# A change to a kernel

A Trainium2 kernel in raw Bass. Each change is traced through the code before it is run; then its result is given, and at the end why.

## The inputs

The reference program's inputs, by name, type and shape:

~~~text
L0_attn_x: float32 [8, 512, 128]
L0_attn_w_qkv: float32 [128, 384]
L0_attn_w_out: float32 [128, 128]
L0_attn_b_out: float32 [128]
L0_attn_mask_logits: float32 [5]
L0_ffn_Wr: float32 [8, 128]
L0_ffn_br: float32 [8]
L0_ffn_W1: float32 [8, 512, 128]
L0_ffn_b1: float32 [8, 512]
L0_ffn_W2: float32 [8, 128, 512]
L0_ffn_b2: float32 [8, 128]
L0_ffn_gamma: float32 [128]
L0_ffn_beta: float32 [128]
~~~

## The kernel

This version passes the check below. Parts that the changes do not touch are left out, as marked.

~~~python
from contextlib import ExitStack
import numpy as np
import concourse.bass as bass
from concourse import mybir
from concourse.alu_op_type import AluOpType as ALU
ACT = mybir.ActivationFunctionType
F32 = mybir.dt.float32
F32R = mybir.dt.float32r
BF16 = mybir.dt.bfloat16
I32 = mybir.dt.int32
U32 = mybir.dt.uint32
X = mybir.AxisListType.X
NB = 8
SCALE = 1.0 / np.sqrt(8.0)
EPS = 1e-5
# ... lines 16 to 30 stand in the diff
REGION = [512 * (hi - lo) for lo, hi in GROUPS]
ALL_TILES = sum(TILES)
UNITS = 4 * ALL_TILES
GROUP_OF = [0] * 6 + [1] * 2
# ... lines 35 to 45 stand in the diff
    def wait_ge(self, sem, n):
        if n > self.passed.get(id(sem), 0):
            self.engine.wait_ge(sem, n)
            self.passed[id(sem)] = n
def batch_at(G, offset):
    b, rest = divmod(G - offset, HS)
    return b if rest == 0 and 0 <= b < NB else None
def group_at(G, offset):
    n, rest = divmod(G - offset, 8)
    return n if rest == 0 and 0 <= n < 4 * NB else None
# ... lines 56 to 62 left out
def ring_order():
    uses = []
    for G in TICKS:
# ... lines 66 to 68 left out
        for name, at in (("q", T_Q), ("k", T_K), ("v", T_V)):
# ... lines 70 to 76 left out
        if batch_at(G, T_RANK) is not None:
            uses.append(("rank", batch_at(G, T_RANK)))
        if tile_at(G, T_XT) is not None:
            uses.append(("x", tile_at(G, T_XT)))
# ... lines 81 to 86 stand in the diff
                  basis, center, ident_c, tri_c, ids_c, base_c, trash_c, spare_c, table_c, out):
    with ExitStack() as ctx:
        def sb(name, shape, dt=F32):
            return ctx.enter_context(nc.sbuf_tensor(name, shape, dt))
        def psum(name, shape):
            return ctx.enter_context(nc.psum_tensor(name, shape, F32))
        def sem(name):
            return ctx.enter_context(nc.semaphore(name))
        def sems(name, n):
            return [sem(f"{name}{i}") for i in range(n)]
        def dram(name, shape, dt=F32):
            return nc.dram_tensor(name, shape, dt, kind="Internal").ap()
        pe, act, dve, pool, sp = nc.tensor, nc.scalar, nc.vector, nc.gpsimd, nc.sync
# ... lines 100 to 118 stand in the diff
        s_oh, s_ids, s_pos, s_base, s_tab = sem("s_oh"), sem("s_ids"), sem("s_pos"), sem("s_base"), sem("s_tab")
        s_xh, s_xl, s_at, s_h, s_relu, s_hh, s_y, s_ye, s_z = (
            sem(f"s_{n}") for n in ("xh", "xl", "at", "h", "relu", "hh", "y", "ye", "z"))
        s_hl = [sem("s_hl_dve"), sem("s_hl_pool")]
        s_f, s_nrm, s_x1b, s_gam, s_f2, s_fin = (
            sem(f"s_{n}") for n in ("f", "nrm", "x1b", "gam", "f2", "fin"))
        s_cbn, s_cmv, s_sd, s_crs, s_nm = (sems(f"s_{n}", 2) for n in ("cbn", "cmv", "sd", "crs", "nm"))
        psS = [psum(f"psS{i}", [128, 2, 512]) for i in range(2)]
        psT = [psum(f"psT{i}", [128, 512]) for i in range(3)]
        psO = psum("psO", [128, 512])
        ident = sb("ident", [128, 128])
        CW = sb("CW", [128, 136])
# ... lines 131 to 135 left out
        ga, be = sb("ga", [128, 128]), sb("be", [128, 128])
        brs = sb("brs", [128, 8])
        ml = sb("ml", [128, 8])
        epsb = sb("epsb", [128, 1])
        tri, ones = sb("tri", [128, 128], BF16), sb("ones", [128, 128], BF16)
        IDS = sb("IDS", [128, 8, 2, 4], I32)
        base0, base = sb("base0", [128, 2, 8]), sb("base", [128, 2, 8])
        TC = sb("TC", [128, 8 + 64 + 19 + 8])
        fill = sb("fill", [128, 4, ROW])
        QK = [sb(f"QK{i}", [128, 2, 2048], F32R) for i in range(2)]
        P = sb("P", [128, 12, 512])
        X1 = sb("X1", [128, 8, 4, 128])
        W = [sb(f"W{i}", [128, 2048], F32R) for i in range(WB)]
        BT = [sb(f"BT{i}", [128, 5]) for i in range(WB)]
        rw = sb("rw", [128, 2, 1024])
        V = [sb(f"V{i}", [128, 4, 16, 16]) for i in range(2)]
        xTs = [sb(f"xTs{i}", [128, 512]) for i in range(4)]
# ... lines 153 to 160 stand in the diff
        R = [sb(f"R{i}", [128, 4, 136]) for i in range(2)]
        STG = [sb(f"STG{i}", [128, 2, 4, ROW]) for i in range(2)]
# ... lines 163 to 175 left out
        tcmp, tsum = sb("tcmp", [128, 19, 8]), sb("tsum", [128, 4, 19])
# ... lines 177 to 184 stand in the diff
        qk0 = QK[0][:].rearrange("p a b -> p (a b)")
        qk1 = QK[1][:].rearrange("p a b -> p (a b)")
        xh = [qk0[:, 512 * i:512 * i + 512] for i in range(2)]
        xl = [qk0[:, 1024 + 512 * i:1024 + 512 * i + 512] for i in range(2)]
        hH = [qk0[:, 2048 + 512 * i:2048 + 512 * i + 512] for i in range(4)]
        hL = [qk1[:, 512 * i:512 * i + 512] for i in range(4)]
# ... lines 191 to 203 stand in the diff
        xs = [dram(f"xs{i}", (8 * REGION[i] + 512 * SPARE[i], ROW)) for i in range(2)]
        yd = dram("yd", (2 * 4096 + 512 * ALL_TILES, 128))
        out_v = out.rearrange("b (t p) d -> b p t d", p=128)
        yd_v = yd[0:8192, :].rearrange("(b t p c) d -> b p t c d", t=4, p=128, c=2)
# ... lines 208 to 210 left out
        def over(ap):
# ... lines 212 to 218 stand in the diff
            count = {"q": 2 * n + 1, "k": 2 * n + 2, "rank": n + 2, "z": 4 * n + 4}.get(name, n + 1)
            return freed_by[name], count
        def bank(name, n):
            return psT[PLACE[name, n] % 3]
        def h_bank(n):
            return (psS[0][:, 0, :], psS[0][:, 1, :], psS[1][:, 0, :])[n % 3]
# ... lines 225 to 231 stand in the diff
            o = Once(sp)
            sp.dma_start(bs[:, 0:640], basis).then_inc(d_first, 16)
            sp.dma_start(wqk_t, wqkvT).then_inc(d_first, 16)
# ... lines 235 to 248 left out
            sp.dma_start(base0[:].rearrange("p g e -> p (g e)"), rows(base_c)).then_inc(d_rest, 16)
            sp.dma_start(TC[:], rows(table_c)).then_inc(d_rest, 16)
            sp.dma_start(fill[:].rearrange("p a b -> p (a b)"), trash_c).then_inc(d_rest, 16)
# ... lines 252 to 262 stand in the diff
                if b:
                    if b >= 4:
                        o.wait_ge(s_xtb, b - 3)
                    sp.dma_start(xTs[b % 4][:], xT[:, 512 * b:512 * b + 512]).then_inc(d_x[b % 4], 16)
                for w, at in ((0, T_Q), (1, T_K)):
# ... lines 268 to 275 left out
                    hi, lo = qhi[:, w, :], qlo[:, w, :]
# ... lines 277 to 279 left out
                for half, at in ((0, T_K), (1, T_HALF)):
                    b = batch_at(G, at)
                    if b is None:
# ... lines 283 to 289 stand in the diff
                    for j in range(4):
# ... lines 291 to 312 stand in the diff
                        sp.dma_start(rw[:, e % 2, 0:512], w1T[:, 512 * e + 1024:512 * e + 1536]
# ... lines 314 to 321 stand in the diff
                    sp.dma_start(dst.rearrange("e (p r) c -> p e (r c)", r=4),
                                 fill[:].rearrange("p a b -> p (a b)").unsqueeze(1).to_broadcast([128, 8, 4 * ROW])
                                 ).then_inc(d_fill, 16)
                n = group_at(G, T_OE)
                if n is not None:
# ... lines 327 to 334 stand in the diff
                    o.wait_ge(d_ow[0], 32 * (b + 1))
                    o.wait_ge(d_ow[1], 32 * (b + 1))
                    if b:
# ... lines 338 to 352 stand in the diff
                i = tile_at(G, T_LOAD)
                if i is not None:
                    k = 0 if i < TILES[0] else 1
                    n = i - k * TILES[0]
                    if n == 0:
                        o.wait_ge(s_tab, 2 * (k + 1))
                        lo, hi = GROUPS[k]
                        for c in range(2):
                            o.wait_ge(d_send[c], 64 * hi)
                        o.wait_ge(d_fill, 16 * (2 + hi))
                    if i == 0:
                        o.wait_ge(d_ws, 128)
# ... lines 365 to 371 stand in the diff
                    if i >= WB:
                        o.wait_ge(s_y, 4 * (i - WB) + 4)
                        o.wait_ge(s_ye, i - WB + 1)
                    sp.dma_start(W[i % WB][:].bitcast(F32),
# ... lines 376 to 392 stand in the diff
            o = Once(pe)
            def take(name, n):
                v = PLACE[name, n]
# ... lines 396 to 404 left out
            for G in TICKS:
# ... lines 406 to 412 left out
                if u is not None:
# ... lines 414 to 416 left out
                    if u >= 2:
                        o.wait_ge(s_max, u - 1)
                    q, k = QK[b % 2][:, 0, 512 * g + 128 * t:512 * g + 128 * t + 128], QK[b % 2][:, 1, 512 * g:512 * g + 512]
                if v is not None:
# ... lines 421 to 428 stand in the diff
                        r = slice(32 * j, 32 * j + 24)
                        pe.matmul(psS[u % 2][:, j % 2, :], q[r], k[r], start=True, stop=True).then_inc(s_s, 1)
# ... lines 431 to 454 left out
                if b is not None:
                    o.wait_ge(d_v, 16)
                    ps = take("v", b)
                    for t in range(4):
                        mm = pe.matmul(ps[:, 128 * t:128 * t + 128], xTs[b % 4][:, 128 * t:128 * t + 128], wvs[:],
                                       start=True, stop=True)
# ... lines 461 to 470 stand in the diff
                        o.wait_ge(s_on, b + 1)
                        o.wait_ge(s_xtb, b + 1)
                        ps = take("out", 2 * b + half)
# ... lines 474 to 479 left out
                if b is not None:
                    o.wait_ge(s_tri, 1)
                    o.wait_ge(s_one, 2 * b + 2)
                    ps = take("rank", b)
                    pe.matmul(ps[:, 0:40], tri[:], m01[b % 2][:], start=True, stop=False)
                    for s in range(1, 5):
                        mm = pe.matmul(ps[:, 8 * s:40], ones[:], m01[b % 2][:, 0:40 - 8 * s], start=False, stop=s == 4)
                    mm.then_inc(p_rank, 1)
# ... lines 488 to 493 stand in the diff
                    mm.then_inc(p_x, 1)
                n = G - T_B
# ... lines 496 to 505 left out
                    pe.matmul(h_bank(n), wh, xh[i % 2], start=False, stop=True).then_inc(s_h, 1)
                n = G - T_B - D_Y
                if 0 <= n < UNITS:
                    i, c = divmod(n, 4)
                    o.wait_ge(*lows(n))
                    if c == 0:
                        o.wait_ge(s_oe, 4 * NB)
                        if i >= 2:
                            o.wait_ge(s_ye, i - 1)
                    wh = W[i % WB][:, 1024 + 128 * c:1024 + 128 * c + 128]
# ... lines 516 to 526 left out
        def scalar_program():
            o = Once(act)
            o.wait_ge(d_first, 48)
            act.activation(ml[:, 0:5], ml[:, 0:5], ACT.Exp, scale=-1.0).then_inc(s_sig, 1)
            o.wait_ge(s_fold, 2)
# ... lines 532 to 543 stand in the diff
                        o.wait_ge(s_pv, u // 2 - 2)
# ... lines 545 to 550 stand in the diff
                        o.wait_ge(p_qk, 2 * b + w + 1)
                        if b:
# ... lines 553 to 558 stand in the diff
                    act.copy(woX[:], psS[1][:, 0, 0:136]).then_inc(s_set, 1)
                n = group_at(G, T_OE)
# ... lines 561 to 604 left out
                if 0 <= n < UNITS:
                    i, c = divmod(n, 4)
                    o.wait_ge(s_h, n + 1)
                    if n < 3:
                        o.wait_ge(s_wlo, 16)
                    else:
                        o.wait_ge(*lows(n - 3))
                    act.activation(hF[n % 3], h_bank(n), ACT.Relu, bias=BT[i % WB][:, c:c + 1]).then_inc(s_relu, 1)
# ... lines 613 to 641 stand in the diff
            o.wait_ge(s_sig, 2)
            dve.reciprocal(ml[:, 0:5], ml[:, 0:5]).then_inc(s_sig, 1)
            o.wait_ge(s_sig, 3)
            o.wait_ge(d_first, 48)
            dve.tensor_scalar(cm, bs[:, 0:128], ml[:, 0:1], None, ALU.mult).then_inc(s_cm, 1)
            for f in range(1, 5):
                o.wait_ge(s_cm, f)
                dve.scalar_tensor_tensor(out=cm, in0=bs[:, 128 * f:128 * f + 128], scalar=ml[:, f:f + 1], in1=cm,
                                         op0=ALU.mult, op1=ALU.add).then_inc(s_cm, 1)
            for G in TICKS:
                u = step_at(G, 0)
# ... lines 653 to 661 stand in the diff
                        o.wait_ge(s_qhi, 2 * b + w + 1)
                        if b:
                            o.wait_ge(d_qw[(b - 1) % 2], 96 * ((b - 1) // 2 + 1))
# ... lines 665 to 671 stand in the diff
                b = batch_at(G, T_LN)
                if b is not None:
                    o.wait_ge(s_r, 2 * b + 2)
# ... lines 675 to 726 left out
                    dve.tensor_tensor(pos[:], bank("rank", b)[:, 0:32].rearrange("p (t e) -> p t e", t=4),
                                      over_t(base[:, k, :], 8), ALU.add).then_inc(s_pos, 1)
                    o.wait_ge(s_pos, 5 * b + 1)
                    dve.tensor_tensor(base[:, k, :], bank("rank", b)[:, 32:40], base[:, k, :], ALU.add).then_inc(s_base, 1)
# ... lines 731 to 741 left out
                i = tile_at(G, T_XT)
                if i is not None:
# ... lines 744 to 752 stand in the diff
                if 0 <= n < UNITS:
                    o.wait_ge(s_relu, n + 1)
                    if n >= 4:
                        o.wait_ge(s_y, n - 3)
                    dve.tensor_copy(hH[n % 4], hF[n % 3]).then_inc(s_hh, 1)
# ... lines 758 to 793 stand in the diff
            lo, hi = GROUPS[k]
# ... lines 795 to 825 left out
            dve.scalar_tensor_tensor(out=tab[k][:, 1, 0:nt_k], in0=tsum[:, 1, 0:nt_k], scalar=512.0,
                                     in1=tsum[:, 0, 0:nt_k], op0=ALU.mult, op1=ALU.add).then_inc(s_tab, 1)
        s_tcount = sem("s_tcount")
        def gpsimd_program():
# ... lines 830 to 836 stand in the diff
            for i in range(2):
# ... lines 838 to 866 stand in the diff
# ... lines 867 to 869 left out
                    pool.tensor_scalar(xTb[:], xTs[b % 4][:], bo[:, 0:1], None, ALU.add).then_inc(s_xtb, 1)
# ... lines 871 to 877 stand in the diff
                    pool.tensor_tensor(On[:], Oc[:], Dr[:], ALU.mult).then_inc(s_on, 1)
                b = next((batch_at(G, T_NEWT + k) for k in range(3) if batch_at(G, T_NEWT + k) is not None), None)
# ... lines 880 to 917 left out
                for q in range(4):
                    b = batch_at(G, T_SEND + q)
                    if b is not None:
# ... lines 921 to 925 left out
                        o.wait_ge(d_fill, 16 * (3 + b))
                        for c in range(2):
                            pool.indirect_dma_start(
                                xs[k], bass.IndirectOffsetOnAxis(posi[b % 2][:, c, q:q + 1], 0),
                                STG[b % 2][:, c, q, :], None).then_inc(d_send[b % 2], 16)
                n = G - T_B
                if 0 <= n < UNITS and low_on_pool(n):
                    o.wait_ge(s_hh, n + 1)
                    pool.tensor_tensor(hL[n % 4], hF[n % 3], hH[n % 4], ALU.subtract).then_inc(s_hl[1], 1)
                i = tile_at(G, T_ZT)
                if i is not None:
                    o.wait_ge(s_at, i + 1)
# ... lines 938 to 956 stand in the diff
# ... lines 957 to 975 left out
    spare = (8192 + 4 * p[:, None] + np.arange(4)).astype(np.int32)
    base = np.array([[REGION[g] * e for e in range(8)] for g in range(2)], np.float32)
# ... lines 978 to 980 left out
    tri = (p[:, None] < p[None, :]).astype(np.float32)
# ... lines 982 to 1016 left out
~~~

## The check

Each version is built for the chip and then run in the instruction-level simulator with its race detector on. The run must end, and the outputs must be finite and agree with the reference within bounds. A version can fail by a data race, a semaphore race, a deadlock, NaN or inf, wrong values, a read of memory that it has not written, or a refusal by the build. The simulator fills memory that was never written with NaN and refuses most reads of bytes that still belong to an earlier tile.

## Change 1, to the kernel above

~~~diff
--- before.py
+++ after.py
@@ -16,15 +16,15 @@
 MAGIC = 0x5F3759DF
 HS = 32
 STEPS = HS * NB
-LAG = 19
-T_XIN, T_Q, T_K, T_HALF, T_V, T_MX = -18, -14, -13, 3, 5, 9
+LAG = 15
+T_XIN, T_Q, T_K, T_HALF, T_V, T_MX = -18, -14, -13, 3, 5, 11
 T_PV = LAG + 3
 T_OE = T_PV + 7
-T_OL, T_REC, T_XB = T_OE + 26, T_OE + 28, 60
-T_NORM, T_OUT, T_LN = 64, 66, 69
-T_NEWT, T_X1, T_ROUTE, T_GAP, T_W, T_ONE = 70, 75, 76, 77, 78, 78
-T_RANK, T_STAGE, T_SEND = 80, 79, 84
-T_TABLE = T_SEND + 5
+T_OL, T_REC, T_RB, T_XB = T_OE + 28, T_OE + 32, T_OE + 35, 60
+T_NORM, T_OUT, T_LN = 67, 69, 73
+T_NEWT, T_X1, T_ROUTE, T_GAP, T_W, T_ONE = 75, 79, 82, 83, 85, 85
+T_STAGE, T_RANK, T_SEND = 86, 88, 91
+T_TABLE = T_SEND + 7
 GROUPS = ((0, 6), (6, 8))
 TILES = [(2 * 512 * (hi - lo) + 8 * 511) // 512 for lo, hi in GROUPS]
 SPARE = [n - 2 * (hi - lo) for n, (lo, hi) in zip(TILES, GROUPS)]
@@ -35,11 +35,14 @@
 ROW = 132
 T_B = STEPS + T_PV - 1
 D_Y = 3
-T_XT, T_LOAD, T_YE, T_ZT = -3, -6, 4 + D_Y, 5 + D_Y
-C_AT = [T_B + 4 * (TILES[0] - 1) + T_ZT + 5 + 7 * k for k in range(6)] + [
+T_XT, T_LOAD, T_YE, T_ZT = -3, -8, 4 + D_Y, 5 + D_Y
+C_AT = [T_B + 4 * (TILES[0] - 1) + T_ZT + 5 + 5 * k for k in range(6)] + [
     T_B + 4 * (ALL_TILES - 1) + T_ZT + 4 + 3 * k for k in range(2)]
+C_STAGES = ("load", "sum", "beta", "sd0", "rs0", "norm0", "gamma", "bn1", "sd1", "rs1", "norm1", "store")
+C_APART = [dict(zip(C_STAGES, at)) for at in ((0, 4, 5, 6, 8, 10, 12, 15, 17, 19, 21, 23),
+                                              (0, 2, 2, 3, 3, 4, 5, 6, 7, 7, 8, 10))]
 G_END = C_AT[7] + 14
-XB, WB = 5, 3
+XB, WB, ZB, AB = 6, 4, 3, 6
 class Once:
     def __init__(self, engine):
         self.engine, self.passed = engine, {}
@@ -81,6 +84,8 @@
         if tile_at(G, T_ZT) is not None:
             uses.append(("z", tile_at(G, T_ZT)))
     return uses
+def final_at(G, stage):
+    return [b for b in range(NB) if G == C_AT[b] + C_APART[b // 6][stage]]
 USES = ring_order()
 PLACE = {use: n for n, use in enumerate(USES)}
 def build_program(nc, x, xT, wqkvT, wv, w_outT, b_out, mlog, wrT, br, w1T, w2T, biasT, gamma, beta,
@@ -100,19 +105,19 @@
         d_first, d_v, d_out_w, d_rest, d_id = (sem(f"d_{n}") for n in ("first", "v", "out_w", "rest", "id"))
         d_raw, d_ws = sems("d_raw", 2), sem("d_ws")
         d_x = sems("d_x", 4)
-        d_qw, d_q0, d_q1, d_mw, d_ow, d_ol, d_dl, d_rw, d_rl = (
-            sems(f"d_{n}", 2) for n in ("qw", "q0", "q1", "mw", "ow", "ol", "dl", "rw", "rl"))
-        d_mr = sems("d_mr", 2)
+        d_qw, d_q0, d_q1, d_ow, d_ol, d_dl, d_rw, d_rl = (
+            sems(f"d_{n}", 2) for n in ("qw", "q0", "q1", "ow", "ol", "dl", "rw", "rl"))
         d_fill, d_send = sem("d_fill"), sems("d_send", 2)
-        d_w, d_xb, d_yd = sems("d_w", WB), sems("d_xb", XB), sems("d_yd", 3)
+        d_w, d_xb, d_yd = sems("d_w", WB), sems("d_xb", XB), sems("d_yd", ZB)
         d_yc, d_fin = sems("d_yc", 3), sems("d_fin", 2)
-        s_ones, s_eps, s_tri, s_zero, s_sig, s_cm, s_fold, s_set, s_whi, s_wlo = (
-            sem(f"s_{n}") for n in ("ones", "eps", "tri", "zero", "sig", "cm", "fold", "set", "whi", "wlo"))
+        s_ones, s_eps, s_idr, s_tri, s_zero, s_sig, s_cm, s_fold, s_set, s_whi, s_wlo = (
+            sem(f"s_{n}") for n in ("ones", "eps", "idr", "tri", "zero", "sig", "cm", "fold", "set", "whi", "wlo"))
+        s_clear = sems("s_clear", 2)
         p_qk, p_v, p_mx, p_out, p_rank, p_x, p_z = (
             sem(f"p_{n}") for n in ("qk", "v", "mx", "out", "rank", "x", "z"))
         s_s, s_max, s_t, s_exp, s_pv, s_oe = (sem(f"s_{n}") for n in ("s", "max", "t", "exp", "pv", "oe"))
-        s_qhi, s_qlo, s_vs, s_neg, s_mhi, s_mlo, s_rec, s_xtb, s_on, s_r = (
-            sem(f"s_{n}") for n in ("qhi", "qlo", "vs", "neg", "mhi", "mlo", "rec", "xtb", "on", "r"))
+        s_qhi, s_qlo, s_vs, s_qt, s_mhi, s_mlo, s_rec, s_xtb, s_on, s_r = (
+            sem(f"s_{n}") for n in ("qhi", "qlo", "vs", "qt", "mhi", "mlo", "rec", "xtb", "on", "r"))
         s_bn, s_mv, s_rs, s_x1, s_stg, s_lg, s_top, s_idx, s_idf, s_one, s_gap, s_gexp, s_den, s_wa = (
             sem(f"s_{n}") for n in ("bn", "mv", "rs", "x1", "stg", "lg", "top", "idx", "idf", "one", "gap",
                                     "gexp", "den", "wa"))
@@ -153,8 +158,9 @@
         xTb = sb("xTb", [128, 512])
         qhi, qlo = sb("qhi", [128, 2, 512], F32R), sb("qlo", [128, 2, 512], F32R)
         mx = [sb(f"mx{i}", [128, 16]) for i in range(3)]
-        neg = [sb(f"neg{i}", [16, 128]) for i in range(2)]
-        mh = [sb(f"mh{i}", [16, 2, 128], F32R) for i in range(2)]
+        M = [sb(f"M{i}", [128, 4, 128], F32R) for i in range(2)]
+        QT = [sb(f"QT{i}", [128, 512], F32R) for i in range(3)]
+        identR = sb("identR", [128, 128], F32R)
         Oe = sb("Oe", [128, 2, 512])
         Oc, Dr, On = (sb(n, [128, 512]) for n in ("Oc", "Dr", "On"))
         Dc, Rc = sb("Dc", [128, 64]), sb("Rc", [128, 64])
@@ -177,8 +183,8 @@
         tab = [sb(f"tab{i}", [128, 2, 19], I32) for i in range(2)]
         XT = [sb(f"XT{i}", [128, 4, ROW]) for i in range(XB)]
         spare = sb("spare", [128, 4], I32)
-        at_row = [sb(f"at_row{i}", [128, 4], I32) for i in range(4)]
-        zt = [sb(f"zt{i}", [128, 4, 128]) for i in range(3)]
+        at_row = [sb(f"at_row{i}", [128, 4], I32) for i in range(AB)]
+        zt = [sb(f"zt{i}", [128, 4, 128]) for i in range(ZB)]
         cst = [sb(f"cst{i}", [128, 4, 6]) for i in range(2)]
         cmv = [sb(f"cmv{i}", [128, 4, 2]) for i in range(2)]
         csd, crs, cnm = ([sb(f"{n}{i}", [128, 4]) for i in range(2)] for n in ("csd", "crs", "cnm"))
@@ -191,13 +197,11 @@
         hF = [rw[:].rearrange("p a b -> p (a b)")[:, 512 * i:512 * i + 512] for i in range(3)]
         pf = P[:].rearrange("p a b -> p (a b)")
         yc = [pf[:, 1024 * i:1024 * i + 1024].rearrange("p (t c d) -> p t c d", t=4, c=2) for i in range(3)]
-        F = [pf[:, 3072 + 512 * i:3072 + 512 * i + 512].rearrange("p (t d) -> p t d", t=4) for i in range(2)]
-        N = [pf[:, 4096 + 512 * i:4096 + 512 * i + 512].rearrange("p (t d) -> p t d", t=4) for i in range(2)]
+        F = [pf[:, 3072 + 512 * i:3072 + 512 * i + 512].rearrange("p (t d) -> p t d", t=4) for i in range(4)]
         yT = [pf[:, 5120 + 512 * i:5120 + 512 * i + 512] for i in range(2)]
         bs = Oe[:].rearrange("p a b -> p (a b)")
         wqk_t, cm = Oc[:, 0:256], Oc[:, 256:384]
         qk_dram = [dram(f"qk_dram{i}", (4, 2, 3, 8, 2048)) for i in range(2)]
-        m_dram = [dram(f"m_dram{i}", (16, 2, 128)) for i in range(2)]
         o_dram = [dram(f"o_dram{i}", (4, 128, 512)) for i in range(2)]
         r_dram = [dram(f"r_dram{i}", (16, 512)) for i in range(2)]
         ws = dram("ws", (8, 128, 2048))
@@ -212,7 +216,7 @@
             return ap.unsqueeze(2).to_broadcast([128, 4, 8])
         def over_t(ap, n, t=4):
             return ap.unsqueeze(1).to_broadcast([128, t, n])
-        freed_by = {"t": s_exp, "q": s_qlo, "k": s_qlo, "v": s_vs, "mx": s_neg, "out": s_r, "rank": s_base,
+        freed_by = {"t": s_exp, "q": s_qlo, "k": s_qlo, "v": s_vs, "mx": s_qt, "out": s_r, "rank": s_base,
                     "x": s_xl, "z": s_z}
         def freed(use):
             name, n = use
@@ -225,7 +229,7 @@
         def y_bank(i):
             return (psS[1][:, 1, :], psO[:])[i % 2]
         def low_on_pool(n):
-            return n % 4 == 0
+            return False
         def lows(n):
             return (s_hl[1], n // 4 + 1) if low_on_pool(n) else (s_hl[0], n - n // 4)
         def sync_program():
@@ -252,11 +256,6 @@
             sp.dma_start(spare[:], spare_c).then_inc(d_rest, 16)
             sp.dma_start(ga[:], rows(gamma)).then_inc(d_rest, 16)
             sp.dma_start(be[:], rows(beta)).then_inc(d_rest, 16)
-            o.wait_ge(d_rest, 144)
-            for i in range(2):
-                sp.dma_start(xs[i][8 * REGION[i]:, :].rearrange("(s p r) c -> p s (r c)", p=128, r=4),
-                             fill[:].rearrange("p a b -> p (a b)").unsqueeze(1).to_broadcast(
-                                 [128, SPARE[i], 4 * ROW])).then_inc(d_fill, 16)
             row = expert = None
             for G in TICKS:
                 b = batch_at(G, T_XIN)
@@ -283,7 +282,7 @@
                         continue
                     i = b % 2
                     o.wait_ge(d_qw[i], 96 * (b // 2 + 1))
-                    o.wait_ge(s_ones, 2)
+                    o.wait_ge(s_clear[i], 2)
                     if b >= 2:
                         o.wait_ge(s_t, 64 * (b - 2) + 32 * half + 32)
                     c = slice(1024 * half, 1024 * half + 1024)
@@ -291,22 +290,8 @@
                         sp.dma_start(QK[i][32 * j:32 * j + 24, :, c].bitcast(F32),
                                      qk_dram[i][j, :, :, :, c].rearrange("w r d q -> (r d) w q")
                                      ).then_inc((d_q0, d_q1)[half][i], 16)
-                n = group_at(G, T_MX + 2)
-                if n is not None:
-                    b, g = divmod(n, 4)
-                    o.wait_ge(s_mlo, n + 1)
-                    if n >= 2:
-                        o.wait_ge(d_mr[n % 2], 32 * (n // 2))
-                    sp.dma_start(m_dram[n % 2], mh[n % 2][:].bitcast(F32)).then_inc(d_mw[n % 2], 16)
-                    if b >= 2:
-                        o.wait_ge(s_t, 64 * (b - 2) + 16 * g + 16)
-                    o.wait_ge(d_mw[n % 2], 16 * (n // 2 + 1))
-                    md = m_dram[n % 2].rearrange("(t j) n q -> n j t q", j=4)
-                    for k in range(2):
-                        sp.dma_start(QK[b % 2][24 + k:128:32, 0, 512 * g:512 * g + 512].rearrange(
-                            "j (t q) -> j t q", t=4).bitcast(F32), md[k]).then_inc(d_mr[n % 2], 16)
-                e = (G - T_K) // 3
-                if (G - T_K) % 3 == 0 and 0 <= e < 8:
+                e = (G - 14) // 16
+                if (G - 14) % 16 == 0 and 0 <= e < 8:
                     o.wait_ge(s_wlo, 2 * e + 2)
                     sp.dma_start(ws[e], W[e % WB][:].bitcast(F32)).then_inc(d_ws, 16)
                     if e < 6:
@@ -314,8 +299,15 @@
                                      ).then_inc(d_raw[e % 2], 16)
                         sp.dma_start(rw[:, e % 2, 512:1024], w2T[:, 512 * e + 1024:512 * e + 1536]
                                      ).then_inc(d_raw[e % 2], 16)
+                if G in (44, 76):
+                    i = G // 76
+                    o.wait_ge(d_rest, 144)
+                    sp.dma_start(xs[i][8 * REGION[i]:, :].rearrange("(s p r) c -> p s (r c)", p=128, r=4),
+                                 fill[:].rearrange("p a b -> p (a b)").unsqueeze(1).to_broadcast(
+                                     [128, SPARE[i], 4 * ROW])).then_inc(d_fill, 16)
                 b = batch_at(G, 40)
                 if b is not None:
+                    o.wait_ge(d_rest, 144)
                     k = GROUP_OF[b]
                     r0 = 512 * (b - GROUPS[k][0])
                     dst = xs[k][0:8 * REGION[k], :].rearrange("(e w) c -> e w c", e=8)[:, r0:r0 + 512, :]
@@ -327,8 +319,8 @@
                     b, g = divmod(n, 4)
                     o.wait_ge(s_oe, n + 1)
                     if b >= 2 and g == 0:
-                        o.wait_ge(d_ol[b % 2], 64 * (b // 2))
-                        o.wait_ge(d_dl[b % 2], 64 * (b // 2))
+                        o.wait_ge(d_ol[b % 2], 16 * (b // 2))
+                        o.wait_ge(d_dl[b % 2], 16 * (b // 2))
                     sp.dma_start(o_dram[b % 2][g], Oe[:, g % 2, :]).then_inc(d_ow[g % 2], 16)
                 b = batch_at(G, T_OL)
                 if b is not None:
@@ -338,15 +330,14 @@
                         o.wait_ge(s_rec, b)
                         o.wait_ge(s_on, b)
                     ov = o_dram[b % 2].rearrange("g (j r) q -> g j r q", j=4)
-                    for g in range(4):
-                        sp.dma_start(Dc[32 * g:32 * g + 32, :], ov[g, :, 8, :].rearrange("j (s c) -> j s c", s=8)
-                                     ).then_inc(d_dl[b % 2], 16)
-                    for g in range(4):
-                        sp.dma_start(Oc[32 * g:32 * g + 32, :], ov[g, :, 0:8, :]).then_inc(d_ol[b % 2], 16)
+                    sp.dma_start(Dc[:], ov[:, :, 8, :].rearrange("g j (s c) -> g j s c", s=8)).then_inc(d_dl[b % 2], 16)
+                    sp.dma_start(Oc[:], ov[:, :, 0:8, :]).then_inc(d_ol[b % 2], 16)
                 b = batch_at(G, T_REC)
                 if b is not None:
                     o.wait_ge(s_rec, b + 1)
                     sp.dma_start(r_dram[b % 2].rearrange("h (s c) -> (h s) c", s=8), Rc[:]).then_inc(d_rw[b % 2], 16)
+                b = batch_at(G, T_RB)
+                if b is not None:
                     o.wait_ge(d_rw[b % 2], 16 * (b // 2 + 1))
                     o.wait_ge(s_tri, 1)
                     sp.dma_start(Dr[:], r_dram[b % 2].unsqueeze(1).to_broadcast([16, 8, 512])).then_inc(d_rl[b % 2], 16)
@@ -365,7 +356,7 @@
                     expert = sp.value_load(tab[k][0:1, 0, n:n + 1], min_val=0, max_val=7)
                     row = sp.value_load(tab[k][0:1, 1, n:n + 1], min_val=0, max_val=8 * REGION[k] + 512 * SPARE[k] - 512)
                     if i >= XB:
-                        o.wait_ge(d_yd[(i - XB) % 3], 64 * ((i - XB) // 3 + 1))
+                        o.wait_ge(d_yd[(i - XB) % ZB], 64 * ((i - XB) // ZB + 1))
                     sp.dma_start(XT[i % XB][:].rearrange("p r c -> p (r c)"),
                                  xs[k][bass.ds(row, 512), :].rearrange("(p r) c -> p (r c)", r=4)
                                  ).then_inc(d_xb[i % XB], 16)
@@ -376,17 +367,16 @@
                                  ws[bass.ds(expert, 1)].rearrange("o p c -> p (o c)")).then_inc(d_w[i % WB], 16)
                     sp.dma_start(BT[i % WB][:], biasT[bass.ds(expert, 1)].rearrange("o p c -> p (o c)")
                                  ).then_inc(d_w[i % WB], 16)
-                for b in range(NB):
-                    if G == C_AT[b]:
-                        last = TILES[0] if b < 6 else ALL_TILES
-                        for k in range(3):
-                            o.wait_ge(d_yd[k], 64 * len([i for i in range(last) if i % 3 == k]))
-                        if b >= 3:
-                            o.wait_ge(s_f, 2 * (b - 2))
-                        sp.dma_start(yc[b % 3], yd_v[b]).then_inc(d_yc[b % 3], 16)
-                    if G == C_AT[b] + 10:
-                        o.wait_ge(s_fin, 4 * (b + 1))
-                        sp.dma_start(out_v[b], F[b % 2]).then_inc(d_fin[b % 2], 16)
+                for b in final_at(G, "load"):
+                    last = TILES[0] if b < 6 else ALL_TILES
+                    for k in range(ZB):
+                        o.wait_ge(d_yd[k], 64 * len([i for i in range(last) if i % ZB == k]))
+                    if b >= 3:
+                        o.wait_ge(s_f, 2 * (b - 2))
+                    sp.dma_start(yc[b % 3], yd_v[b]).then_inc(d_yc[b % 3], 16)
+                for b in final_at(G, "store"):
+                    o.wait_ge(s_fin, 4 * (b + 1))
+                    sp.dma_start(out_v[b], F[b % 4]).then_inc(d_fin[b % 2], 16)
             for i in range(2):
                 o.wait_ge(d_fin[i], 16 * NB // 2)
         def tensor_program():
@@ -421,8 +411,8 @@
                     vb, vm = divmod(v, HS)
                     vg, vt, vp = vm // 8, vm // 2 % 4, vm % 2
                     n = 4 * vb + vg
-                    o.wait_ge(d_mr[n % 2], 32 * (n // 2 + 1))
-                    vk, vq = QK[vb % 2][:, 1, 512 * vg + 128 * vt:512 * vg + 128 * vt + 128], QK[vb % 2][:, 0, 512 * vg:512 * vg + 512]
+                    o.wait_ge(s_qt, n + 1)
+                    vk, vq = QK[vb % 2][:, 1, 512 * vg + 128 * vt:512 * vg + 128 * vt + 128], QT[n % 3][:]
                     banks = [take("t", 2 * v), take("t", 2 * v + 1)]
                 if u is not None:
                     for j in (2 * p, 2 * p + 1):
@@ -461,10 +451,16 @@
                     mm.then_inc(p_v, 1)
                 n = group_at(G, T_MX)
                 if n is not None:
-                    o.wait_ge(d_id, 16)
-                    o.wait_ge(s_max, 8 * n + 8)
+                    b, g = divmod(n, 4)
+                    o.wait_ge(s_idr, 1)
+                    o.wait_ge(s_mlo, n + 1)
+                    o.wait_ge((d_q0, d_q1)[g // 2][b % 2], 64 * (b // 2 + 1))
                     ps = take("mx", n)
-                    pe.transpose(ps[0:16, 0:128], mx[n % 3][:], ident[:]).then_inc(p_mx, 1)
+                    pe.matmul(ps[:], identR[:], QK[b % 2][:, 0, 512 * g:512 * g + 512], start=True, stop=False)
+                    for t in range(4):
+                        mm = pe.matmul(ps[:, 128 * t:128 * t + 128], M[n % 2][:, t, :], identR[:], start=False,
+                                       stop=t == 3)
+                    mm.then_inc(p_mx, 1)
                 for half in range(2):
                     b = batch_at(G, T_OUT + half)
                     if b is not None:
@@ -488,6 +484,7 @@
                 i = tile_at(G, T_XT)
                 if i is not None:
                     o.wait_ge(d_xb[i % XB], 16 * (i // XB + 1))
+                    o.wait_ge(d_id, 16)
                     ps = take("x", i)
                     for r in range(4):
                         mm = pe.transpose(ps[:, 128 * r:128 * r + 128], XT[i % XB][:, r, 0:128], ident[:])
@@ -532,12 +529,6 @@
             act.mul(wqk[:, 0, :], psS[0][:, 0, 0:128], float(SCALE)).then_inc(s_set, 1)
             act.copy(wqk[:, 1, :], psS[0][:, 0, 128:256]).then_inc(s_set, 1)
             for G in TICKS:
-                n = group_at(G, T_MX + 1)
-                if n is not None:
-                    o.wait_ge(p_mx, n + 1)
-                    if n >= 2:
-                        o.wait_ge(s_mlo, n - 1)
-                    act.mul(neg[n % 2][:], bank("mx", n)[0:16, 0:128], -1.0).then_inc(s_neg, 1)
                 u = step_at(G, LAG)
                 if u is not None:
                     if u >= 6:
@@ -545,6 +536,12 @@
                     for k in range(2):
                         o.wait_ge(s_t, 2 * u + k + 1)
                         act.activation(P[:, (2 * u + k) % 12, :], bank("t", 2 * u + k)[:], ACT.Exp).then_inc(s_exp, 1)
+                n = group_at(G, T_MX)
+                if n is not None:
+                    o.wait_ge(p_mx, n + 1)
+                    if n >= 3:
+                        o.wait_ge(s_t, 16 * (n - 2))
+                    act.copy(QT[n % 3][:], bank("mx", n)[:]).then_inc(s_qt, 1)
                 for name, at, w in (("q", T_Q, 0), ("k", T_K, 1)):
                     b = batch_at(G, at)
                     if b is not None:
@@ -553,6 +550,8 @@
                             o.wait_ge(d_qw[(b - 1) % 2], 96 * ((b - 1) // 2 + 1))
                         act.copy(qhi[:, w, :], bank(name, b)[:]).then_inc(s_qhi, 1)
                 if G == T_K + 1:
+                    o.wait_ge(d_id, 16)
+                    act.copy(identR[:], ident[:]).then_inc(s_idr, 1)
                     o.wait_ge(s_fold, 3)
                     act.copy(CW[:, 128:136], psS[0][:, 1, 0:8]).then_inc(s_set, 1)
                     o.wait_ge(s_fold, 4)
@@ -613,29 +612,27 @@
                 i = tile_at(G, T_ZT)
                 if i is not None:
                     o.wait_ge(p_z, i + 1)
-                    if i >= 3:
-                        o.wait_ge(d_yd[i % 3], 64 * (i // 3))
+                    if i >= ZB:
+                        o.wait_ge(d_yd[i % ZB], 64 * (i // ZB))
                     for r in range(4):
-                        act.mul(zt[i % 3][:, r, :], bank("z", i)[:, 128 * r:128 * r + 128],
+                        act.mul(zt[i % ZB][:, r, :], bank("z", i)[:, 128 * r:128 * r + 128],
                                 XT[i % XB][:, r, 129:130]).then_inc(s_z, 1)
-                for b in range(NB):
-                    for k, at in ((0, 3), (1, 7)):
-                        if G == C_AT[b] + at:
-                            o.wait_ge(s_cmv[k], 4 * b + 4)
-                            o.wait_ge(s_eps, 1)
-                            act.activation(csd[k][:], cmv[k][:, :, 1], ACT.Sqrt, bias=epsb[:]).then_inc(s_sd[k], 1)
-                        if G == C_AT[b] + at + 1:
-                            o.wait_ge(s_nm[k], b + 1)
-                            src, dst = ((F, N), (N, F))[k]
-                            if k == 0 and b >= 2:
-                                o.wait_ge(s_fin, 4 * (b - 1))
-                            for t in range(4):
-                                act.activation(dst[b % 2][:, t, :], src[b % 2][:, t, :], ACT.Identity,
-                                               bias=cnm[k][:, t:t + 1], scale=crs[k][:, t:t + 1]
-                                               ).then_inc((s_nrm, s_fin)[k], 1)
+                for k in range(2):
+                    for b in final_at(G, ("sd0", "sd1")[k]):
+                        o.wait_ge(s_cmv[k], 4 * b + 4)
+                        o.wait_ge(s_eps, 1)
+                        act.activation(csd[k][:], cmv[k][:, :, 1], ACT.Sqrt, bias=epsb[:]).then_inc(s_sd[k], 1)
+                    for b in final_at(G, ("norm0", "norm1")[k]):
+                        f = F[b % 4]
+                        o.wait_ge(s_nm[k], b + 1)
+                        for t in range(4):
+                            act.activation(f[:, t, :], f[:, t, :], ACT.Identity, bias=cnm[k][:, t:t + 1],
+                                           scale=crs[k][:, t:t + 1]).then_inc((s_nrm, s_fin)[k], 1)
         def vector_program():
             o = Once(dve)
             dve.memset(On[:], 0.0).then_inc(s_zero, 1)
+            dve.memset(QK[0][:, 0, :].bitcast(F32), 0.0).then_inc(s_clear[0], 1)
+            dve.memset(QK[0][:, 1, :].bitcast(F32), 1.0).then_inc(s_clear[0], 1)
             dve.memset(epsb[:], EPS).then_inc(s_eps, 1)
             o.wait_ge(s_sig, 1)
             dve.tensor_scalar(ml[:, 0:5], ml[:, 0:5], 1.0, None, ALU.add).then_inc(s_sig, 1)
@@ -653,9 +650,10 @@
                 if u is not None:
                     n, m = divmod(u, 8)
                     if n >= 3:
-                        o.wait_ge(p_mx, n - 2)
+                        o.wait_ge(s_mlo, n - 2)
                     o.wait_ge(s_s, 2 * u + 2)
-                    dve.tensor_reduce(mx[n % 3][:, 2 * m:2 * m + 2], psS[u % 2][:], X, ALU.max).then_inc(s_max, 1)
+                    dve.tensor_reduce(mx[n % 3][:, 2 * m:2 * m + 2], psS[u % 2][:], X, ALU.max, negate=True
+                                      ).then_inc(s_max, 1)
                 for name, at, w in (("q", T_Q, 0), ("k", T_K, 1)):
                     b = batch_at(G, at)
                     if b is not None:
@@ -665,7 +663,7 @@
                         dve.tensor_tensor(qlo[:, w, :], bank(name, b)[:], qhi[:, w, :], ALU.subtract).then_inc(s_qlo, 1)
                 b = batch_at(G, T_REC)
                 if b is not None:
-                    o.wait_ge(d_dl[b % 2], 64 * (b // 2 + 1))
+                    o.wait_ge(d_dl[b % 2], 16 * (b // 2 + 1))
                     if b:
                         o.wait_ge(d_rw[(b - 1) % 2], 16 * ((b - 1) // 2 + 1))
                     dve.reciprocal(Rc[:], Dc[:]).then_inc(s_rec, 1)
@@ -744,9 +742,9 @@
                     o.wait_ge(s_xh, i + 1)
                     dve.tensor_tensor(xl[i % 2], bank("x", i)[:], xh[i % 2], ALU.subtract).then_inc(s_xl, 1)
                     o.wait_ge(d_xb[i % XB], 16 * (i // XB + 1))
-                    if i >= 4:
-                        o.wait_ge(d_yd[(i - 4) % 3], 64 * ((i - 4) // 3 + 1))
-                    dve.scalar_tensor_tensor(out=at_row[i % 4][:], in0=spare[:], scalar=512 * i,
+                    if i >= AB:
+                        o.wait_ge(d_yd[(i - AB) % ZB], 64 * ((i - AB) // ZB + 1))
+                    dve.scalar_tensor_tensor(out=at_row[i % AB][:], in0=spare[:], scalar=512 * i,
                                              in1=XT[i % XB][:, :, 128].bitcast(I32), op0=ALU.add, op1=ALU.min
                                              ).then_inc(s_at, 1)
                 n = G - T_B
@@ -758,36 +756,34 @@
                     if not low_on_pool(n):
                         o.wait_ge(s_hh, n + 1)
                         dve.tensor_tensor(hL[n % 4], hF[n % 3], hH[n % 4], ALU.subtract).then_inc(s_hl[0], 1)
-                for b in range(NB):
-                    f, at = F[b % 2], G - C_AT[b]
-                    if at == 2:
-                        o.wait_ge(d_yc[b % 3], 16 * (b // 3 + 1))
-                        if b >= 2:
-                            o.wait_ge(d_fin[b % 2], 16 * (b // 2))
-                        dve.tensor_tensor(f, yc[b % 3][:, :, 0, :], yc[b % 3][:, :, 1, :], ALU.add).then_inc(s_f, 1)
-                        o.wait_ge(s_f, 2 * b + 1)
-                        dve.tensor_tensor(f, f, X1[:, b], ALU.add).then_inc(s_f, 1)
-                        o.wait_ge(s_f, 2 * b + 2)
-                    if at == 6:
-                        o.wait_ge(s_f2, b + 1)
-                    for k in range(2):
-                        if at == 2 + 4 * k:
-                            src = (F, N)[k][b % 2]
-                            for t in range(4):
-                                dve.bn_stats(cst[k][:, t, :], src[:, t, :]).then_inc(s_cbn[k], 1)
-                            o.wait_ge(s_cbn[k], 4 * b + 4)
-                            if b:
-                                o.wait_ge(s_nm[k], b)
-                            for t in range(4):
-                                dve.bn_aggr(cmv[k][:, t, :], cst[k][:, t, :]).then_inc(s_cmv[k], 1)
-                        if at == 3 + 4 * k:
-                            o.wait_ge(s_sd[k], b + 1)
-                            if b:
-                                o.wait_ge((s_nrm, s_fin)[k], 4 * b)
-                            dve.reciprocal(crs[k][:], csd[k][:]).then_inc(s_crs[k], 1)
-                            o.wait_ge(s_crs[k], b + 1)
-                            dve.scalar_tensor_tensor(out=cnm[k][:], in0=cmv[k][:, :, 0], scalar=-1.0,
-                                                     in1=crs[k][:], op0=ALU.mult, op1=ALU.mult).then_inc(s_nm[k], 1)
+                for b in final_at(G, "sum"):
+                    f = F[b % 4]
+                    o.wait_ge(d_yc[b % 3], 16 * (b // 3 + 1))
+                    if b >= 4:
+                        o.wait_ge(d_fin[b % 2], 16 * (b // 2 - 1))
+                    dve.tensor_tensor(f, yc[b % 3][:, :, 0, :], yc[b % 3][:, :, 1, :], ALU.add).then_inc(s_f, 1)
+                    o.wait_ge(s_f, 2 * b + 1)
+                    dve.tensor_tensor(f, f, X1[:, b], ALU.add).then_inc(s_f, 1)
+                    o.wait_ge(s_f, 2 * b + 2)
+                for k in range(2):
+                    for b in final_at(G, ("sum", "bn1")[k]):
+                        if k:
+                            o.wait_ge(s_f2, b + 1)
+                        for t in range(4):
+                            dve.bn_stats(cst[k][:, t, :], F[b % 4][:, t, :]).then_inc(s_cbn[k], 1)
+                        o.wait_ge(s_cbn[k], 4 * b + 4)
+                        if b:
+                            o.wait_ge(s_nm[k], b)
+                        for t in range(4):
+                            dve.bn_aggr(cmv[k][:, t, :], cst[k][:, t, :]).then_inc(s_cmv[k], 1)
+                    for b in final_at(G, ("rs0", "rs1")[k]):
+                        o.wait_ge(s_sd[k], b + 1)
+                        if b:
+                            o.wait_ge((s_nrm, s_fin)[k], 4 * b)
+                        dve.reciprocal(crs[k][:], csd[k][:]).then_inc(s_crs[k], 1)
+                        o.wait_ge(s_crs[k], b + 1)
+                        dve.scalar_tensor_tensor(out=cnm[k][:], in0=cmv[k][:, :, 0], scalar=-1.0,
+                                                 in1=crs[k][:], op0=ALU.mult, op1=ALU.mult).then_inc(s_nm[k], 1)
         def table(o, k):
             nt_k, region = TILES[k], REGION[k]
             most = region // 512
@@ -830,7 +826,9 @@
             o = Once(pool)
             newton_done = 0
             for i in range(2):
-                pool.memset(QK[i][:, 1, :].bitcast(F32), 1.0).then_inc(s_ones, 1)
+                pool.memset(M[i][:].bitcast(F32), 0.0).then_inc(s_ones, 1)
+            for i in range(2):
+                pool.memset(QK[1][:, i, :].bitcast(F32), float(i)).then_inc(s_clear[1], 1)
             for i in range(2):
                 pool.memset(V[i][:], 1.0).then_inc(s_ones, 1)
             pool.memset(ones[:], 1.0).then_inc(s_ones, 1)
@@ -838,29 +836,30 @@
                 pool.memset(m01[i][:], 0.0).then_inc(s_ones, 1)
                 pool.memset(STG[i][:], 0.0).then_inc(s_ones, 1)
             for G in TICKS:
-                n = group_at(G, T_MX + 1)
+                n = group_at(G, T_MX - 2)
                 if n is not None:
-                    o.wait_ge(s_neg, n + 1)
+                    m = M[n % 2][:].rearrange("q t (j r) -> q t j r", j=4)
+                    neg = mx[n % 3][:].rearrange("q (t j) -> q t j", t=4)
+                    o.wait_ge(s_max, 8 * n + 8)
                     if n >= 2:
-                        o.wait_ge(d_mw[n % 2], 16 * (n // 2))
-                    pool.tensor_copy(mh[n % 2][:, 0, :], neg[n % 2][:]).then_inc(s_mhi, 1)
+                        o.wait_ge(p_mx, n - 1)
+                    pool.tensor_copy(m[:, :, :, 24], neg).then_inc(s_mhi, 1)
                     o.wait_ge(s_mhi, n + 1)
-                    pool.tensor_tensor(mh[n % 2][:, 1, :], neg[n % 2][:], mh[n % 2][:, 0, :], ALU.subtract).then_inc(s_mlo, 1)
-                e = (G - T_Q) // 3
-                if (G - T_Q) % 3 == 0 and 0 <= e < 8:
-                    if e == 0:
-                        o.wait_ge(d_rest, 144)
-                        pool.tensor_copy(base[:], base0[:]).then_inc(s_base, 1)
-                        pool.tensor_copy(tri[:], Dr[:, 0:128]).then_inc(s_tri, 1)
+                    pool.tensor_tensor(m[:, :, :, 25], neg, m[:, :, :, 24], ALU.subtract).then_inc(s_mlo, 1)
+                if G == T_Q:
+                    o.wait_ge(d_rest, 144)
+                    pool.tensor_copy(base[:], base0[:]).then_inc(s_base, 1)
+                    pool.tensor_copy(tri[:], Dr[:, 0:128]).then_inc(s_tri, 1)
+                e, k = divmod((G - 3) // 8, 2)
+                if (G - 3) % 8 == 0 and 0 <= e < 8:
                     o.wait_ge(d_raw[e % 2], 32 * (e // 2 + 1))
                     if e >= WB:
                         o.wait_ge(d_ws, 16 * (e - WB + 1))
-                    for k in range(2):
-                        raw, hi = rw[:, e % 2, 512 * k:512 * k + 512], W[e % WB][:, 1024 * k:1024 * k + 512]
-                        pool.tensor_copy(hi, raw).then_inc(s_whi, 1)
-                        o.wait_ge(s_whi, 2 * e + k + 1)
-                        pool.tensor_tensor(W[e % WB][:, 1024 * k + 512:1024 * k + 1024], raw, hi, ALU.subtract
-                                           ).then_inc(s_wlo, 1)
+                    raw, hi = rw[:, e % 2, 512 * k:512 * k + 512], W[e % WB][:, 1024 * k:1024 * k + 512]
+                    pool.tensor_copy(hi, raw).then_inc(s_whi, 1)
+                    o.wait_ge(s_whi, 2 * e + k + 1)
+                    pool.tensor_tensor(W[e % WB][:, 1024 * k + 512:1024 * k + 1024], raw, hi, ALU.subtract
+                                       ).then_inc(s_wlo, 1)
                 b = batch_at(G, T_XB)
                 if b is not None:
                     o.wait_ge(d_out_w, 64)
@@ -871,7 +870,7 @@
                 b = batch_at(G, T_NORM)
                 if b is not None:
                     o.wait_ge(s_fold, 1)
-                    o.wait_ge(d_ol[b % 2], 64 * (b // 2 + 1))
+                    o.wait_ge(d_ol[b % 2], 16 * (b // 2 + 1))
                     o.wait_ge(d_rl[b % 2], 16 * (b // 2 + 1))
                     if b:
                         o.wait_ge(p_out, 2 * b)
@@ -938,19 +937,18 @@
                     for r in range(4):
                         o.wait_ge(s_z, 4 * i + r + 1)
                         pool.indirect_dma_start(
-                            yd, bass.IndirectOffsetOnAxis(at_row[i % 4][:, r:r + 1], 0),
-                            zt[i % 3][:, r, :], None).then_inc(d_yd[i % 3], 16)
-                for b in range(NB):
-                    if G == C_AT[b] + 2:
-                        o.wait_ge(s_f, 2 * b + 2)
-                        pool.tensor_tensor(X1[:, b], X1[:, b], over_t(be[:], 128), ALU.add).then_inc(s_x1b, 1)
-                    if G == C_AT[b] + 5:
-                        n = N[b % 2]
-                        o.wait_ge(s_nrm, 4 * b + 4)
-                        pool.tensor_tensor(n, n, over_t(ga[:], 128), ALU.mult).then_inc(s_gam, 1)
-                        o.wait_ge(s_gam, b + 1)
-                        o.wait_ge(s_x1b, b + 1)
-                        pool.tensor_tensor(n, n, X1[:, b], ALU.add).then_inc(s_f2, 1)
+                            yd, bass.IndirectOffsetOnAxis(at_row[i % AB][:, r:r + 1], 0),
+                            zt[i % ZB][:, r, :], None).then_inc(d_yd[i % ZB], 16)
+                for b in final_at(G, "beta"):
+                    o.wait_ge(s_f, 2 * b + 2)
+                    pool.tensor_tensor(X1[:, b], X1[:, b], over_t(be[:], 128), ALU.add).then_inc(s_x1b, 1)
+                for b in final_at(G, "gamma"):
+                    f = F[b % 4]
+                    o.wait_ge(s_nrm, 4 * b + 4)
+                    pool.tensor_tensor(f, f, over_t(ga[:], 128), ALU.mult).then_inc(s_gam, 1)
+                    o.wait_ge(s_gam, b + 1)
+                    o.wait_ge(s_x1b, b + 1)
+                    pool.tensor_tensor(f, f, X1[:, b], ALU.add).then_inc(s_f2, 1)
         sync_program()
         tensor_program()
         scalar_program()
~~~

### Trace

1. The diff, hunk by hunk.
- Constants: LAG 19 to 15, T_MX 9 to 11, later offsets move, new T_RB; T_LOAD -8, C_AT spacing, C_STAGES/C_APART, XB 6, WB 4, ZB 3, AB 6.
- `final_at` is added.
- Semaphores: d_mw, d_mr and s_neg go; s_idr, s_clear and s_qt come.
- Buffers: neg and mh go; M, QT, identR come; at_row has AB copies, zt has ZB; F has four slots and N goes; m_dram goes.
- `freed_by["mx"]` becomes s_qt.
- `low_on_pool` returns False; `lows` stays.
- Sync: spare fills move to G 44 and 76; clearing wait is s_clear; the m_dram round trip goes; ws stores move; Dc/Oc loads merge to one DMA each; Dr load moves to T_RB; final-stage loops are rewritten.
- Tensor: t matmuls read QT; the mx transpose becomes five matmuls; d_id wait moves.
- Scalar: QT copy, identR copy, in-place norms on F.
- Vector: QK[0] clears, negated max, new waits, final stages.
- Pool: M clears, QK[1] clears, M columns 24 and 25, weight splitting by halves, final stages.

2. QK clearing. DVE writes QK[0][:, 0] = 0 and QK[0][:, 1] = 1, each incrementing s_clear[0]. Pool writes QK[1][:, i] = float(i), incrementing s_clear[1] twice. Sync's `o.wait_ge(s_clear[i], 2)` precedes the loads of both slots. Rows 24 to 31 of q are 0 and of k are 1 in both slots. Nothing is missing.

3. Is M laid out properly? mx[n%3] is [128, 16], column 2m+.. = 4t+j. `m[:, :, :, 24]` is column 32j+24 of block t. With M as lhsT and identR as rhs, the output row is 32j+24 and the column is q, added to the identity product of q. The first matmul has start=True over all 512 columns and the four others add on 128-column slices of one bank. F32R operands meet F32R operands. The accumulation is well formed.

4. M and mx reuse. Pool writes M[n%2] after p_mx ≥ n-1 for n ≥ 2: n=2 needs p_mx 1, group 0, the last reader of M[0]. DVE writes mx[n%3] after s_mlo ≥ n-2: n=3 needs 1, Pool's last read of group 0. Both close. Pool's M copy at n=0 comes after the memset in the same queue, and Pool's own wait for `s_whi` ≥ 1 at G = 3 stands between them.

5. QT reuse. ACT writes QT[n%3] at n=3 after s_t ≥ 16. Group 0 makes 8 steps with two t increments each, 16 in all, and PE's t matmuls wait s_qt ≥ n+1. Is this circular? Group n is copied in tick 8n+11 while its t steps start at LAG, tick 8n+15, and group n-3 finished at 8(n-3)+22 = 8n-2. No cycle appears. Reloading QK q for b+2 waits s_t, which follows s_qt and so p_mx, which covers the new PE read of q.

6. Fills. Order is fill 0 at 40, spare 0 at 44, fill 1 at 72, spare 1 at 76, fill 2 at 104. Send b=0 waits 48 = 16·3, fills counted in issue order being fill 0, spare 0, fill 1. Send b=1 waits 64, which includes fill 1. Tile loads wait 16·(2+hi), all of the issues so far. The required fill is in each count when taken in issue order.

7. Weights. Pool half k of expert e runs at G = 3+16e+8k; the store is at 14+16e after s_wlo ≥ 2e+2. With WB = 4, e=4 waits d_ws ≥ 16, and the raw buffer refill stands after the same s_wlo. These counts match.

8. Merged Oc/Dc loads. One DMA each, 16 per batch on parity semaphores. DVE waits 16·(b//2+1), Pool the same, and the writer of o_dram waits 16·(b//2). Consistent.

9. Final stages. F[b%4] at b=4 waits d_fin[0] ≥ 16·(2-1) = 16, batch 0's store. b=6 waits 32, batches 0 and 2. In-place norm 0 waits s_nm, which follows the bn reads on DVE; gamma waits s_nrm 4b+4; bn1 waits s_f2. That chain is closed.

10. The low halves: `low_on_pool(n)` now returns False, so Pool issues no hL subtraction and DVE runs `dve.tensor_tensor(hL[n % 4], hF[n % 3], hH[n % 4], ALU.subtract).then_inc(s_hl[0], 1)` for every n. After unit n, s_hl[0] is n+1. The waits come from `lows(n)`, which now always gives `(s_hl[0], n - n // 4)`. Does that still name unit n? Under the old split units 0, 4, 8 were on Pool, so DVE's count after n=1 was 1 and n - n//4 = 1. Now:
- n=0: needs 1, waits for 0. `Once.wait_ge` issues nothing since 0 > 0 is false.
- n=1: needs 2, waits for 1.
- n=3: needs 4, waits for 3.
- n=4: needs 5, waits for 3.
- n=100: needs 101, waits for 75.
- n=UNITS-1, UNITS = 4·ALL_TILES. ALL_TILES = 19+11 = 30 (TILES[0] = (6144+4088)//512 = 19, TILES[1] = (2048+4088)//512 = 11), so n=119 needs 120 and waits for 90.

11. Does another wait order the ACT user? ACT at n=3 does `o.wait_ge(s_h, 4)`, then `lows(0)` with no wait, then writes hF[0] by Relu. DVE reads hF[0] twice for unit 0, in the hH copy and in the subtraction. s_h 4 comes from PE's h matmul of unit 3, whose bank (n%3 = 0) needs only unit 0's Relu to be emptied; its own waits are partly left out. Tile 0's x work precedes unit 0 on DVE. Tile 1's xl follows unit 0, at tick T_B+1, but PE needs it only for unit 4. So no printed edge places DVE's unit-0 subtraction before ACT's write.

12. Does another wait order the PE user? At unit 0 of the y phase, `o.wait_ge(*lows(n))` yields no wait; then s_oe ≥ 32, which concerns earlier work. The matmul lines 516 to 526 are left out; a wait on s_hh there would cover hH only, because hL is written afterwards by a separate DVE instruction. hL[0] lies on QK[1]'s bytes, written by DVE while PE may read them. The Trainium skill's architecture page says engines run in parallel and synchronize only through semaphores, so the three-unit lag D_Y in program position orders nothing.

13. By unit 4 and later the deficit is n//4+1. At n=12 the wait is 9 against 13, a gap of four units, equal to the whole hL ring. DVE's own `s_y, n - 3` wait limits how far ahead it writes but does not push PE back.

14. SBUF growth: M 4 KiB, QT 6 KiB, W 8 KiB, identR 0.5 KiB, XT about 2 KiB, less about 3 KiB. Several allocations are left out, so the total cannot be formed.

15. Weighing: the attention rewrite, the buffer rings and the final stages close. The `lows` formula still counts a split that no longer exists, so ACT's overwrite of hF and PE's read of hL are unordered against DVE from the first units. A detector reports the missing edge even when timing is kind; wrong values would be only a consequence. No wait grew unreachable, so no hang is expected from it. The forecast is a data race on hF/hL between Vector and Scalar or Tensor.

Verdict before the run: it fails with a data race (chance of passing: 4 in 100).

### Result

The version failed with a data race.

~~~text
RaceCondition: Single-core race (core 0)
READ(QK0) without proper synchronization with prior op WRITE(QK0) which is DVE instruction #503, but this READ is only synchronized with DVE instructions through #501.
Prior Instruction I-8797 : DVE TensorCopy wait:S[s_relu]>=1 out=[dt.float32r@QK0_set+2048:[[4096, 128], [1, 512]]] in=[dt.float32@rw_set:[[2048, 128], [1, 512]]]  update:S[s_hh]++1
Current Instruction I-4363 :  PE Matmult out=[dt.float32@psS1_set+512:[[1024, 128], [1, 512]]] in=[dt.float32r@QK0_set+2048:[[4096, 128], [1, 512]], dt.float32r@W0_set+1536:[[2048, 128], [1, 128]]] start_tensor_calc=False stop_tensor_calc=False tile_size=(128, 128) tile_position=(0, 0) 
~~~

## Trying a fix

Steps 10 and 12 found it: PE's unit-0 matmul, I-4363, reads `hH[0]` at `QK0_set+2048`, which DVE's #503, I-8797, writes; PE is synchronized only through #501. `lows(n)` must supply `n + 1` on `s_hl[0]`; that one line serves both callers, PE and ACT.

~~~diff
--- before.py
+++ after.py
@@ -232,5 +232,5 @@
             return False
         def lows(n):
-            return (s_hl[1], n // 4 + 1) if low_on_pool(n) else (s_hl[0], n - n // 4)
+            return s_hl[0], n + 1
         def sync_program():
             o = Once(sp)
~~~

DVE raises `s_hl[0]` for unit n only after `s_hh` reached n+1, so the new count covers both `hH` and `hL` for PE, and `hF` for ACT. DVE's `s_y` wait looks four units back, so no cycle appears. The remaining risk is in the final stages that the race hid: for batches 6 and 7 the `d_fin` wait does not count the store of batch 4 or 5, which may be in flight. That lowers the chance moderately. Chance of passing: 77 in 100.

The patched version passed the check.

The pass confirms the new count: the reported race is gone. The patch cures the fault: each unit waits for its own low half, and nothing of the change is given up. `lows` no longer asks `low_on_pool`, so an edit that sends units back to Pool must change `lows` too. The patched version was not run on a chip.

## Why change 1 failed

The rule is from the Trainium skill's architecture overview: engines synchronize only through semaphores. A wait must therefore count the instruction that it stands for, or one that is ordered after it.

In the earlier kernel unit 0 waited for `s_hl[1]` ≥ 1. Pool's subtraction increments that semaphore after its own wait for `s_hh` ≥ 1, so the copy was covered through it.

On a chip nothing would hold PE back, so stale operands are possible (not run).

The trace in hindsight. The forecast was right. Step 10 decided it, and its sample counts recompute correctly. Steps 12 and 15 put the weight on hF and hL; the message names hH, whose copy the missing wait also left unordered.

Step 6 counted fills in issue order on shared `d_fill`, which by itself proves no particular fill complete where more fills are in flight than the wait counts. Its "all of the issues so far" is also false for group 0: fill 7 is issued at G 264 and the first tile load stands at 265 (the left-out `tile_at` is taken to put tile 0 at `T_B`, as `C_AT` does), so ten fills are out and the wait is for 128, eight of them. Step 7's `d_ws` ≥ 16 has the same limit, because stores 1 to 3 are issued at G 30, 46 and 62, before expert 4 at G 67. Step 12 allowed for left-out lines; the message shows that none of them waits for the copy into `hH`.

To carry over. When work split between two engines moves to one, recompute every wait count derived from the split, starting with unit 0, where a target of 0 means no wait at all. When a buffer ring gets more slots, check whether stores of different slots share a DMA semaphore; where they do, each store that a wait does not count must be ordered after that wait or after the stores that it counts, unless the waiter already knows the counted stores complete.
